# A change to a kernel

A Trainium2 kernel in raw Bass. Each change is traced through the code before it is run; then its result is given, and at the end why.

## The inputs

From the reference program:

~~~python
kernel_name = 'mk_seq_postln_d1_jaxref_r4_864b27'
_drawn_inputs = setup_inputs
def setup_inputs(seed: int=0):
    np.random.seed(seed)
    _w = jnp.asarray
    def _L0_attn_setup():
        import jax, jax.numpy as jnp
        import numpy as np
        B, L, DM = (4, 512, 256)
        key = jax.random.key(seed)
        ks = jax.random.split(key, 13)
        n = lambda k, shape, s=1.0: jax.random.normal(k, shape, dtype=jnp.float32) * s
        W_SCALE = 0.02
        K_SCALE = 0.02
        return {'u': n(ks[0], (B, L, DM)), 'Wq': n(ks[1], (DM, DM), W_SCALE), 'bq': n(ks[2], (DM,), W_SCALE), 'Wk': n(ks[3], (DM, DM), W_SCALE), 'bk': n(ks[4], (DM,), W_SCALE), 'Wv': n(ks[5], (DM, DM), W_SCALE), 'bv': n(ks[6], (DM,), W_SCALE), 'k_kernel': n(ks[7], (DM, L), K_SCALE), 'k_D': n(ks[8], (DM,)), 'ssm_kernel': n(ks[9], (DM, L), K_SCALE), 'D': n(ks[10], (DM,)), 'Wo': n(ks[11], (DM, DM), W_SCALE), 'bo': n(ks[12], (DM,), W_SCALE)}
    _L0_attn_in = _L0_attn_setup()
    def _L0_ffn_setup():
        import jax, jax.numpy as jnp
        import numpy as np
        import math
        BETA = 0.9
        THRESHOLD = 1.0
        NUM_STEPS = 5
        ALPHA = 2.0
        @jax.custom_vjp
        def spike_fn(u):
            return (u > 0).astype(u.dtype)
        def _spike_fwd(u):
            return (spike_fn(u), u)
        def _spike_bwd(u, g):
            s = jnp.pi / 2.0 * ALPHA * u
            return (g * (ALPHA / 2.0) / (1.0 + s * s),)
        spike_fn.defvjp(_spike_fwd, _spike_bwd)
        key = jax.random.key(seed)
        k1, k2, k3 = jax.random.split(key, 3)
        n_embd = 256
        x = jax.random.normal(k1, (4, 512, n_embd), dtype=jnp.float32)
        W_fc = jax.random.normal(k2, (4 * n_embd, n_embd), dtype=jnp.float32) / math.sqrt(n_embd)
        W_proj = jax.random.normal(k3, (n_embd, 4 * n_embd), dtype=jnp.float32) / math.sqrt(4 * n_embd)
        return {'x': x, 'W_fc': W_fc, 'W_proj': W_proj}
    _L0_ffn_in = _L0_ffn_setup()
    _d = {'L0_attn_u': _L0_attn_in['u'], 'L0_attn_Wq': _L0_attn_in['Wq'], 'L0_attn_bq': _L0_attn_in['bq'], 'L0_attn_Wk': _L0_attn_in['Wk'], 'L0_attn_bk': _L0_attn_in['bk'], 'L0_attn_Wv': _L0_attn_in['Wv'], 'L0_attn_bv': _L0_attn_in['bv'], 'L0_attn_k_kernel': _L0_attn_in['k_kernel'], 'L0_attn_k_D': _L0_attn_in['k_D'], 'L0_attn_ssm_kernel': _L0_attn_in['ssm_kernel'], 'L0_attn_D': _L0_attn_in['D'], 'L0_attn_Wo': _L0_attn_in['Wo'], 'L0_attn_bo': _L0_attn_in['bo'], 'L0_ffn_W_fc': _L0_ffn_in['W_fc'], 'L0_ffn_W_proj': _L0_ffn_in['W_proj']}
    _x0 = _d['L0_attn_u']
    _d['L0_attn_u'] = jax.random.normal(jax.random.fold_in(jax.random.key(seed), 1), (16, 512, 256), dtype=_x0.dtype)
    del _x0
    return _d
def setup_inputs(seed=0):
    import zlib
    import numpy as np
    out = dict(_drawn_inputs(seed))
    spreads = {}
    factors = {'L0_attn_bq': 8.0,
     'L0_attn_bk': 8.0,
     'L0_attn_bv': 8.0,
     'L0_attn_k_kernel': 5.25,
     'L0_attn_k_D': 2.704,
     'L0_attn_ssm_kernel': 5.227}
    for name, (base, spread) in spreads.items():
        noise = np.random.default_rng([zlib.crc32(name.encode()), seed]).standard_normal(out[name].shape)
        drawn = base * np.exp(spread * noise) if base else spread * noise
        out[name] = jnp.asarray(drawn.astype(out[name].dtype))
    for name, factor in factors.items():
        out[name] = (out[name] * factor).astype(out[name].dtype)
    return out
~~~

## The kernel

This version passes the check below. Parts that the changes do not touch are left out, as marked.

~~~python
from contextlib import ExitStack
import concourse.bass as bass
from concourse import mybir
ALU = mybir.AluOpType
ACT = mybir.ActivationFunctionType
F32 = mybir.dt.float32
F16 = mybir.dt.float16
BF16 = mybir.dt.bfloat16
I32 = mybir.dt.int32
AX = mybir.AxisListType
P = 128
B, L, D, F = 16, 512, 256, 1024
NI = L // P
DT = D // P
FT = F // P
TOK = B * L
COL = NI * B
CH = 32
NC = D // CH
G = 8
GPC = CH // G
NG = D // G
HG = G // 2
HP = P // 2
ROWS = P + D * 2 * L
# ... lines 26 to 29 left out
cW, cK1, cK2, cF, cP, cH, cLK, cLV, cBK, cBV, cL1 = range(11)
# ... lines 31 to 33 left out
    one, beta = np.float32(1.0), np.float32(0.9)
# ... lines 35 to 53 left out
def build(nc, uT, u, wcat, wk_n, wv_n, bias, bo, k1, k2, kd1, kd2, woT, wf_n, wfT, wpT, out):
    theta = spike_thresholds()
    STAIRS = 2 * len(theta)
    w16_dram = nc.dram_tensor("w16_dram", [P, NC, 2, DT * 3 * CH], F16, kind="Internal").ap()
    kpad_dram = nc.dram_tensor("kpad_dram", [2, 2, ROWS], F16, kind="Internal").ap()
    with ExitStack() as ctx:
        def sb(name, shape, dt):
            return ctx.enter_context(nc.sbuf_tensor(name, shape, dt))
        def sem(name):
            return ctx.enter_context(nc.semaphore(name))
        qy = sb("qy", [P, D * COL], F32)
        ident = sb("ident", [P, P], F32)
        st = sb("st", [P, 16], F32)
# ... lines 67 to 75 left out
        tmp1 = sb("tmp1", [P, 16], F32)
# ... lines 77 to 83 left out
        at = [0]
        def part(kb, shape, dt, pattern=None, **dims):
# ... lines 86 to 97 left out
        causal = part(0.25, None, F16)
        zeros = part(0.25, None, F16)
        bias_b = part(3, None, F32, "p (c s d) -> p c s d", c=NC, s=3)
        T = part(6 * 8, None, F16, "p (k c a n) -> p k c a n", k=6, c=HG, a=2)
        at[0] = 0
        w16 = part(6, None, F16, "p (c a x) -> p c a x", c=NC, a=2)
        at[0] = kv_at
        k_st = part(8, None, F32, "p (c t n) -> p c t n", c=2, t=DT)
        ksplit = part(8, None, F16, "p (c t a n) -> p c t a n", c=2, t=DT, a=2)
        w_st = part(6, None, F32, "p (c x) -> p c x", c=NC)
        wn_st = part(4, None, F32, "p (c t n) -> p c t n", c=2, t=DT)
        kd_st = part(0.25, None, F32)[:, 0:2 * DT].rearrange("p (c t) -> p c t", c=2)
        at[0] = 0
        wf16 = part(8, None, F16, "p (a t n) -> p a t n", a=2, t=DT)
        wp16 = part(8, None, F16, "p (a t n) -> p a t n", a=2, t=FT)
        wo = part(2, None, F32, "p (t n) -> p t n", t=DT)
        bo_b = part(1, None, F32)
        stage_at = at[0]
        wf_nat = part(8, None, F32, "p (t n) -> p t n", t=FT)
        wf_st = part(8, None, F32, "p (t n) -> p t n", t=DT)
        wp_st = part(8, None, F32, "p (t n) -> p t n", t=FT)
        junk = part(8, None, F32)
        at[0] = stage_at
        hh = part(8, None, F32, "p (r n) -> p r n", r=4)
        h16 = part(16, None, F16, "p (a f n) -> p a f n", a=2, f=FT)
        yT = part(4, None, F32, "p (t n) -> p t n", t=DT)
        rb = part(4, None, F32, "p (i n) -> p i n", i=NI)
        ub = part(8, None, F32, "p (r i n) -> p r i n", r=2, i=NI)
        yst = part(8, None, F32, "p (r i n) -> p r i n", r=2, i=NI)
        x1 = part(8, None, F32, "p (r i n) -> p r i n", r=2, i=NI)
        x16 = part(8, None, F16, "p (r a t n) -> p r a t n", r=2, a=2, t=DT)
        rl = part(16, None, F32, "p (r n) -> p r n", r=FT)
        cnt = part(2, None, BF16)
        x2 = part(4, None, F32, "p (i n) -> p i n", i=NI)
        ob = part(8, None, F32, "p (r i n) -> p r i n", r=2, i=NI)
        bst = part(0.25, None, F32)[:, 0:48].rearrange("p (s i n) -> p s i n", s=2, i=NI)
        mv = part(0.25, None, F32)[:, 0:16].rearrange("p (s i n) -> p s i n", s=2, i=NI)
# ... lines 135 to 137 left out
        ps = ctx.enter_context(nc.psum_tensor("ps", [P, 8, 512], F32))
# ... lines 139 to 141 left out
        PT = ps[:, 0:2, :]
        PW = ps[:, 2:4, :]
        PH = ps[:, 4:6, :]
        PD = ps[:, 6:8, :]
        ld_k, ld_w, ld_f, ld_b = sem("ld_k"), sem("ld_w"), sem("ld_f"), sem("ld_b")
        ld_u = [sem(f"ld_u{n}") for n in range(NU)]
        kpad_zero, kpad_hi, kpad_lo, kpad_out = sem("kpad_zero"), sem("kpad_hi"), sem("kpad_lo"), sem("kpad_out")
        id_zero, id_done = sem("id_zero"), sem("id_done")
        st_done, gm_done, um_done, gu_done = sem("st_done"), sem("gm_done"), sem("um_done"), sem("gu_done")
        squares = sem("squares")
        vlink = sem("vlink")
        scales1, scales2 = sem("scales1"), sem("scales2")
# ... lines 154 to 160 stand in the diff
        proj, proj_read = sem("proj"), sem("proj_read")
        ktmp_ready, k_hi, k_lo = sem("ktmp_ready"), sem("k_hi"), sem("k_lo")
        kv_ready, kv_hi, kv_lo = sem("kv_ready"), sem("kv_hi"), sem("kv_lo")
        y_ready = sem("y_ready")
        ld_wo = sem("ld_wo")
        ld_t = [sem(f"ld_t{n}") for n in range(2)]
        ub_ready, yst_ready = sem("ub_ready"), sem("yst_ready")
        y_turned, yT_ready, wo_done, r_ready = sem("y_turned"), sem("yT_ready"), sem("wo_done"), sem("r_ready")
        ve_ready = [sem(f"ve_ready{n}") for n in range(2)]
        rs_ready, nm_ready, x1_ready = sem("rs_ready"), sem("nm_ready"), sem("x1_ready")
        rs2_ready, nm2_ready, ob_ready = sem("rs2_ready"), sem("nm2_ready"), sem("ob_ready")
        x_turned, x_hi, x_lo = sem("x_turned"), sem("x_hi"), sem("x_lo")
        up_done, rl_ready, hh_ready = sem("up_done"), sem("rl_ready"), sem("hh_ready")
        h_hi, h_lo = sem("h_hi"), sem("h_lo")
        down_done, stair, x2_ready = sem("down_done"), sem("stair"), sem("x2_ready")
        sum_ready, sum2_ready = sem("sum_ready"), sem("sum2_ready")
        moments = [sem(f"moments{n}") for n in range(2)]
        st2_done, gm2_done, scales3 = sem("st2_done"), sem("gm2_done"), sem("scales3")
        stored = [sem(f"stored{n}") for n in range(2)]
        block = ctx.enter_context(nc.Block())
        GC = G * COL
        HC = HG * COL
        ust = qy[:, :].rearrange("p (t n) -> p t n", t=DT)
        def quarter_of(a, quarter):
            return a.rearrange("p (d i b) -> p b i d", d=CH, i=NI)[:, 4 * quarter:4 * quarter + 4]
        def dense(a):
# ... lines 187 to 192 stand in the diff
                for s in range(PAIR):
                    step(s, pair * PAIR, True)
            last = (NC // 2 - 1) * PAIR
            for s in range(PAIR):
                step(s, last, s < GPC)
        @block.sync
        def _(sp):
            for c, k in enumerate((k1, k2)):
                sp.dma_start(k_st[:, c], k.rearrange("(t p) n -> p t n", p=P)).then_inc(ld_k, 16)
            sp.dma_start(w_st, wcat).then_inc(ld_w, 16)
            for c, w in enumerate((wk_n, wv_n)):
                sp.dma_start(wn_st[:, c], w.rearrange("(t p) n -> p t n", p=P)).then_inc(ld_w, 16)
            for n in range(NU):
                sp.dma_start(ust[:, :, n * UP:(n + 1) * UP],
                             uT.rearrange("(t p) n -> p t n", p=P)[:, :, n * UP:(n + 1) * UP]).then_inc(ld_u[n], 16)
            sp.wait_ge(kpad_out, 96)
            def load_windows(conv, half, g):
# ... lines 210 to 217 stand in the diff
                             w16_dram[:, bass.ds(chunk, 1)].rearrange("p c a x -> p (c a x)")
                             ).then_inc(ld_wcur[r], 16)
            for conv, g in ((0, 0), (0, 1), (1, 0)):
                for half in range(2):
                    load_windows(conv, half, g)
            sp.wait_ge(w16_out, 16)
            load_w(0, 0)
            load_w(1, 1)
            for s in range(NG):
                chunk = s // GPC + 2
                if s % GPC == 0 and chunk < NC:
                    sp.wait_ge(proj, GPC * (chunk - 1))
                    load_w(chunk, chunk % 2)
                if s + 2 < NG:
                    for half in range(2):
                        sp.wait_ge(c1_half, 2 * s + half + 1)
                        load_windows(0, half, s + 2)
                if s:
# ... lines 236 to 250 stand in the diff
                sp.wait_ge(ob_ready, b + 1)
                sp.dma_start(out[bass.ds(b * NI, NI)].rearrange("i p n -> p i n"), ob[:, r]).then_inc(stored[r], 16)
            load_u(0, 0)
            load_u(1, 1)
            with sp.Fori(0, B // 2 - 1) as pair:
                for r in range(2):
                    b = pair * 2 + r
                    sp.wait_ge(r_ready, b + 1)
# ... lines 259 to 262 left out
            for r in range(2):
                sp.wait_ge(stored[r], 16 * (B // 2))
        @block.scalar
        def _(act):
# ... lines 267 to 269 left out
            act.dma_start(bias_b.rearrange("p c s d -> p (c s d)"), bias.partition_broadcast(P)).then_inc(ld_b, 16)
            act.wait_ge(scales1, 1)
            for c in range(2):
                nc.scalar.activation(ksplit[:, c, :, 0], k_st[:, c], ACT.Copy,
                                     scale=s1[:, cK1 + c:cK1 + c + 1]).then_inc(kpad_hi, 1)
            nc.scalar.activation(w16[:, :, 0], w_st, ACT.Copy, scale=s1[:, cW:cW + 1]).then_inc(w_hi, 1)
# ... lines 276 to 287 left out
            act.wait_ge(w16_out, 16)
            for n in range(NU):
                nc.scalar.activation(u16[:, 0, :, n * UP:(n + 1) * UP], ust[:, :, n * UP:(n + 1) * UP], ACT.Copy,
                                     scale=s2[:, 0:1]).then_inc(u_hi, 1)
            def k_part(quarter, r, n):
# ... lines 293 to 314 stand in the diff
            def y_turn(i):
                act.wait_ge(y_turned, i + 1)
                nc.scalar.activation(yT, PT, ACT.Copy).then_inc(yT_ready, 1)
            def norm(half, i, r):
                src, dst = (rb, x1[:, r]) if half == 0 else (x2, ob[:, r])
                act.wait_ge((nm_ready, nm2_ready)[half], i + 1)
                for j in range(NI):
                    last = nc.scalar.activation(dst[:, j], src[:, j], ACT.Identity, bias=nm[:, half, j:j + 1],
                                                scale=rs[:, half, j:j + 1])
                last.then_inc((x1_ready, ob_ready)[half], 1)
            def x_turn(i, r):
                act.wait_ge(x_turned, i + 1)
                nc.scalar.activation(x16[:, r, 0], PT, ACT.Copy, scale=X1S).then_inc(x_hi, 1)
            def hidden_relu(i, f):
                act.wait_ge(up_done, i * FT + f + 1)
                if not isinstance(i, int) or i >= 1:
                    act.wait_ge(hh_ready, i * FT + f - FT + 1)
                nc.scalar.activation(rl[:, f], PH[:, f % 2], ACT.Relu, scale=al[:, 4:5]).then_inc(rl_ready, 1)
            def hidden_hi(i, f):
                act.wait_ge(hh_ready, i * FT + f + 1)
                nc.scalar.activation(h16[:, 0, f], hh[:, f % 4], ACT.Copy).then_inc(h_hi, 1)
            def body(i, r, first, last):
                if not last:
                    y_turn(i + 1)
                if not first:
                    act.wait_ge(down_done, i * 2)
                for f in range(FT + 4):
                    if f < FT:
# ... lines 343 to 345 left out
                if not first:
                    act_store_wait(i, r)
                    norm(1, i - 1, 1 - r)
                if not last:
                    norm(0, i + 1, 1 - r)
                    x_turn(i + 1, 1 - r)
            def act_store_wait(i, r):
                if isinstance(i, int):
# ... lines 354 to 366 left out
            with act.Fori(1, B // 2 - 1) as pair:
                stored_turn[1] = pair
                body(pair * 2 + 1, 1, False, False)
                stored_turn[0] = pair
                body(pair * 2 + 2, 0, False, False)
            body(B - 1, 1, False, True)
            act.wait_ge(stored[1], 16 * (B // 2 - 1))
            norm(1, B - 1, 1)
        @block.gpsimd
        def _(pool):
            nc.gpsimd.memset(ident[:, :], 0.0).then_inc(id_zero, 1)
            nc.gpsimd.memset(zeros, 0.0).then_inc(kpad_zero, 1)
# ... lines 379 to 384 stand in the diff
            nc.gpsimd.affine_select(out=causal, in_=causal, compare_op=ALU.is_ge, fill=0.0,
                                    base=0, pattern=[[1, P]], channel_multiplier=-1).then_inc(id_done, 1)
            pool.wait_ge(st_done, 1)
            nc.gpsimd.partition_all_reduce(gm[:, 0:NST], st[:, 0:NST], P, bass.bass_isa.ReduceOp.max
                                           ).then_inc(gm_done, 1)
            pool.wait_ge(um_done, 1)
            nc.gpsimd.partition_all_reduce(gu[:, :], um[:, NU:NU + 1], P, bass.bass_isa.ReduceOp.max
# ... lines 392 to 396 left out
            def step(s, base, more):
                pool.wait_ge(kv_hi, base + s + 1)
                nc.gpsimd.tensor_tensor(kv16[:, s % 2, 1], vbuf[:, s // GPC, group_of(s):group_of(s) + GC],
                                        kv16[:, s % 2, 0], ALU.subtract).then_inc(kv_lo, 1)
                if more:
                    k_part(s % GPC, (s // GPC + 1) % 2, base + s + GPC)
            for quarter in range(GPC):
                k_part(quarter, 0, quarter)
            phase1(pool, step)
            pool.wait_ge(st2_done, 1)
            nc.gpsimd.partition_all_reduce(gm[:, cF:cF + 3], st[:, cF:cF + 3], P, bass.bass_isa.ReduceOp.max
                                           ).then_inc(gm2_done, 1)
            ysrc = qy[:, :].rearrange("p (d i b) -> p i d b", d=D, i=NI)
            def gather(i, r):
                if not isinstance(i, int):
                    pool.wait_ge(y_turned, i - 1)
                nc.gpsimd.tensor_copy(yst[:, r], ysrc[:, :, :, bass.ds(i, 1)].rearrange("p i d b -> p i (d b)")
                                      ).then_inc(yst_ready, 1)
            def add_bo(i, r, nth):
                pool.wait_ge(ld_t[r], 16 * nth)
                nc.gpsimd.tensor_tensor(ub[:, r], ub[:, r],
                                        bo_b[:, 0:D].unsqueeze(1).to_broadcast([P, NI, D]), ALU.add
                                        ).then_inc(ub_ready, 1)
            def h_part(i, f):
                pool.wait_ge(h_hi, i * FT + f + 1)
                nc.gpsimd.tensor_tensor(h16[:, 1, f], hh[:, f % 4], h16[:, 0, f], ALU.subtract).then_inc(h_lo, 1)
            def root(half, i):
                pool.wait_ge((r_ready, x2_ready)[half], i + 1)
                nc.gpsimd.tensor_tensor(ve[:, half], mv[:, half, :, 1], eps[:, :], ALU.add
                                        ).then_inc(ve_ready[half], 1)
# ... lines 427 to 437 stand in the diff
            def body(i, r, nth, left):
                for f in range(FT):
                    h_part(i, f)
                if left:
                    root(0, i + 1)
                if left > 1:
                    gather(i + 2, r)
                    add_bo(i + 2, r, nth)
                root(1, i)
            with pool.Fori(0, B // 2 - 1) as pair:
                body(pair * 2, 0, pair + 2, 2)
                body(pair * 2 + 1, 1, pair + 2, 2)
# ... lines 450 to 452 left out
        def _(pe):
            def project(quarter, r, n, pieces=None):
                if pieces is not None:
                    pe.wait_ge(u_lo, pieces)
                if not isinstance(n, int) or n >= 1:
                    pe.wait_ge(proj_read, n)
                for b in range(4 * quarter, 4 * quarter + 4):
                    for i in range(NI):
                        o = PA[:, b % 4, i * P:i * P + 3 * CH]
                        tok = b * L + i * P
                        k = 0
                        for t in range(DT):
                            for x, w in ((0, 0), (0, 1), (1, 0)):
                                last = nc.tensor.matmul(o, u16[:, x, t, tok:tok + P],
                                                        wcur[:, r, w, t],
                                                        start=(k == 0), stop=(k == 3 * DT - 1))
                                k += 1
# ... lines 470 to 476 stand in the diff
                        for delta in range(NI):
                            cols = (NI - delta) * B
                            for tp, xp in ((0, 0), (0, 1), (1, 0)):
                                win = T[:, 4 + half if conv else s % 2 * 2 + half, c, tp]
                                last = nc.tensor.matmul(out[:, ch * COL + delta * B:(ch + 1) * COL],
                                                        win[:, delta * P:(delta + 1) * P],
                                                        data(xp, ch)[:, 0:cols],
                                                        start=(k == 0), stop=(k == 3 * NI - 1))
                                k += 1
                    last.then_inc(done, 1)
            pe.wait_ge(ld_wcur[0], 16)
            for quarter in range(GPC):
                project(quarter, 0, quarter, (quarter + 1) * NU // GPC)
            def conv1(s, g, k_ready):
                pe.wait_ge(k_lo, k_ready)
                if not isinstance(g, int) or g >= 2:
                    pe.wait_ge(kv_ready, g - 1)
                convolve(0, PC1[:, s % 2], lambda a, ch: k16[:, s // GPC, a,
                                                             group_of(s) + ch * COL:group_of(s) + (ch + 1) * COL],
                         s, g + 1, c1_half)
            def conv2(s, g):
                pe.wait_ge(kv_lo, g + 1)
                if not isinstance(g, int) or g >= 2:
                    pe.wait_ge(y_ready, g - 1)
                convolve(1, PC2[:, s % 2], lambda a, ch: kv16[:, s % 2, a, ch * COL:(ch + 1) * COL],
                         s, g + 1, c2_half)
            def step(s, base, more, first=False):
                g = base + s
                conv1(s, g, base + (s // GPC + 1) * GPC)
                if more:
                    if s % GPC == 0:
                        pe.wait_ge(ld_wcur[(s // GPC + 1) % 2], (chunk_reg[0] + s // GPC + 1) * 16)
                    project(s % GPC, (s // GPC + 1) % 2, g + GPC)
                if not first:
                    conv2((s - 1) % PAIR, g - 1)
            chunk_reg = [0]
            for s in range(PAIR):
                step(s, 0, True, s == 0)
            with pe.Fori(1, NC // 2 - 1) as pair:
                chunk_reg[0] = pair
                for s in range(PAIR):
                    step(s, pair * PAIR, True)
            chunk_reg[0] = NC // 2 - 1
            for s in range(PAIR):
                step(s, NG - PAIR, s < GPC)
            conv2(PAIR - 1, NG - 1)
            def turn(src, done):
                for i in range(NI):
                    for t in range(DT):
                        last = nc.tensor.transpose(PT[:, t, i * P:(i + 1) * P], src[:, i, t * P:(t + 1) * P],
                                                   ident[:, :])
                last.then_inc(done, 1)
            def turn_y(i, r):
                pe.wait_ge(yst_ready, i + 1)
                if not isinstance(i, int) or i >= 1:
                    pe.wait_ge(x_lo, i)
                    pe.wait_ge(x_hi, i)
                turn(yst[:, r], y_turned)
            def project_out(i):
                pe.wait_ge(yT_ready, i + 1)
                if not isinstance(i, int) or i >= 1:
                    pe.wait_ge(r_ready, i)
                for j in range(NI):
                    for t in range(DT):
                        last = nc.tensor.matmul(PW[:, j // 2, (j % 2) * D:(j % 2 + 1) * D], yT[:, t, j * P:(j + 1) * P],
                                                wo[:, t], start=(t == 0), stop=(t == DT - 1))
                last.then_inc(wo_done, 1)
            def turn_x(i, r):
                pe.wait_ge(x1_ready, i + 1)
                turn(x1[:, r], x_turned)
            def up(i, r):
                pe.wait_ge(x_hi, i + 1)
                pe.wait_ge(x_lo, i + 1)
                for f in range(FT):
                    if not (isinstance(i, int) and i == 0 and f < 2):
                        pe.wait_ge(rl_ready, i * FT + f - 1)
                    k = 0
                    for t in range(DT):
                        for w, x in ((0, 0), (0, 1), (1, 0)):
                            last = nc.tensor.matmul(PH[:, f % 2], wf16[:, w, t, f * P:(f + 1) * P], x16[:, r, x, t],
# ... lines 557 to 594 stand in the diff
                body(pair * 2 + 2, 0, False)
            body(B - 1, 1, True)
        @block.vector
        def _(dve):
            links = [0]
            def link(ins):
                links[0] += 1
                ins.then_inc(vlink, 1)
                dve.wait_ge(vlink, links[0])
            def pow2(dst, inv, src, tmp):
                link(nc.vector.tensor_scalar(tmp, src, 1e-12, None, ALU.max))
                link(nc.vector.tensor_scalar(tmp.bitcast(I32), tmp.bitcast(I32), 0x7F800000, None, ALU.bitwise_and))
                link(nc.vector.tensor_scalar(dst.bitcast(I32), tmp.bitcast(I32), -1.0, float(268 << 23),
                                             ALU.mult, ALU.add))
                link(nc.vector.tensor_scalar(inv.bitcast(I32), dst.bitcast(I32), -1.0, float(254 << 23),
                                             ALU.mult, ALU.add))
            link(nc.vector.memset(st[:, :], 0.0))
            dve.wait_ge(ld_k, 64)
            for c in range(2):
                tap0 = k_st[:, c, :, 0:1].rearrange("p t o -> p (t o)")
                link(nc.vector.tensor_tensor(tap0, tap0, kd_st[:, c], ALU.add))
            def max_abs(dst, src, axis=AX.XY):
                link(nc.vector.tensor_reduce(dst, src, axis, ALU.max, apply_absolute_value=True))
            def max_of_row_sums(col, src, n):
                link(nc.vector.tensor_reduce(tmp1[:, 0:n], src, AX.X, ALU.add, apply_absolute_value=True))
                max_abs(st[:, col:col + 1], tmp1[:, 0:n], AX.X)
            for c in range(2):
                max_abs(st[:, cK1 + c:cK1 + c + 1], k_st[:, c])
            max_of_row_sums(cL1, k_st[:, 0], DT)
            dve.wait_ge(ld_w, 48)
            max_abs(st[:, cW:cW + 1], w_st)
# ... lines 626 to 628 left out
            for col, s in ((cBK, 0), (cBV, 1)):
                max_abs(st[:, col:col + 1], bias_b[:, :, s])
            dve.wait_ge(vlink, links[0])
            nc.vector.tensor_copy(st[:, NST:NST + 1], st[:, 0:1]).then_inc(st_done, 1)
            dve.wait_ge(gm_done, 1)
            pow2(s1[:, 0:3], i1[:, 0:3], gm[:, 0:3], tmp1[:, 0:3])
            nc.vector.memset(st[:, cF:cF + 3], 0.0).then_inc(scales1, 1)
            for c in range(2):
                dve.wait_ge(kpad_hi, c + 1)
                nc.vector.scalar_tensor_tensor(ksplit[:, c, :, 1], k_st[:, c], s1[:, cK1 + c:cK1 + c + 1],
                                               ksplit[:, c, :, 0], ALU.mult, ALU.subtract).then_inc(kpad_lo, 1)
            for n in range(NU):
                dve.wait_ge(ld_u[n], 16)
                max_abs(um[:, n:n + 1], ust[:, :, n * UP:(n + 1) * UP])
                if n == 0:
                    dve.wait_ge(w_hi, 1)
                    nc.vector.scalar_tensor_tensor(w16[:, :, 1], w_st, s1[:, cW:cW + 1], w16[:, :, 0],
                                                   ALU.mult, ALU.subtract).then_inc(w_lo, 1)
            nc.vector.tensor_reduce(um[:, NU:NU + 1], um[:, 0:NU], AX.X, ALU.max).then_inc(um_done, 1)
            dve.wait_ge(gu_done, 1)
            link(nc.vector.tensor_copy(m2[:, 0:1], gu[:, :]))
            link(nc.vector.tensor_scalar(tmp1[:, 0:1], gu[:, :], gm[:, cLV:cLV + 1], gm[:, cBV:cBV + 1],
                                         ALU.mult, ALU.add))
            link(nc.vector.tensor_scalar(m2[:, 1:2], gu[:, :], gm[:, cLK:cLK + 1], gm[:, cBK:cBK + 1],
                                         ALU.mult, ALU.add))
            link(nc.vector.tensor_scalar(m2[:, 2:3], m2[:, 1:2], gm[:, cL1:cL1 + 1], tmp1[:, 0:1],
                                         ALU.mult, ALU.mult))
            pow2(s2[:, :], i2[:, :], m2[:, 0:3], tmp1[:, 0:3])
            uw = al[:, 1:2]
            link(nc.vector.tensor_tensor(uw, i2[:, 0:1], i1[:, cW:cW + 1], ALU.mult))
            nc.vector.tensor_tensor(al[:, 0:1], uw, s2[:, 1:2], ALU.mult)
            link(nc.vector.tensor_scalar(tmp1[:, 0:1], s2[:, 2:3], i2[:, 1:2], i1[:, cK1:cK1 + 1], ALU.mult, ALU.mult))
            link(nc.vector.tensor_tensor(al[:, 2:3], tmp1[:, 0:1], uw, ALU.mult))
            nc.vector.tensor_scalar(al[:, 3:4], i2[:, 2:3], i1[:, cK2:cK2 + 1], uw, ALU.mult, ALU.mult)
            nc.vector.tensor_scalar(bias_b[:, :, 1:3], bias_b[:, :, 1:3], s2[:, 0:1], s1[:, cW:cW + 1],
                                    ALU.mult, ALU.mult)
            nc.vector.tensor_scalar(bias_b[:, :, 0], bias_b[:, :, 0], s2[:, 1:2], None, ALU.mult
                                    ).then_inc(scales2, 1)
            dve.wait_ge(scales2, 1)
            def split_u(n):
                dve.wait_ge(u_hi, n + 1)
                cols = slice(n * UP, (n + 1) * UP)
                nc.vector.scalar_tensor_tensor(u16[:, 1, :, cols], ust[:, :, cols], s2[:, 0:1], u16[:, 0, :, cols],
                                               ALU.mult, ALU.subtract).then_inc(u_lo, 1)
            def read_projection(quarter, r, n, chunk):
                dve.wait_ge(proj, n + 1)
                if not isinstance(n, int) or n >= 2:
                    dve.wait_ge(k_lo, n - 1)
                tiles = PA.rearrange("p b (i x) -> p (b i) x", i=NI)
                kt = ktmp[:, quarter % 2].rearrange("p (m d) -> p m d", d=CH)
                for s, dst in ((0, kt), (1, quarter_of(vbuf[:, r], quarter)),
                               (2, quarter_of(qy[:, bass.ds(chunk * CH * COL, CH * COL)], quarter))):
                    bb = bias_b[:, bass.ds(chunk, 1), s].to_broadcast([P, 4 * NI, CH])
                    src = tiles[:, :, s * CH:(s + 1) * CH]
                    if s == 0:
                        nc.vector.scalar_tensor_tensor(dst, src, al[:, 0:1], bb, ALU.mult, ALU.add
                                                       ).then_inc(ktmp_ready, 1)
                    else:
# ... lines 687 to 692 stand in the diff
                if quarter == 0:
                    dve.wait_ge(u_lo, 2)
                if quarter:
                    read_projection(quarter - 1, 0, quarter - 1, 0)
            read_projection(GPC - 1, 0, GPC - 1, 0)
            def times_v(s, g, n):
                dve.wait_ge(c1_half, 2 * g + 2)
                dve.wait_ge(proj_read, n)
                v = vbuf[:, s // GPC, group_of(s):group_of(s) + GC]
                nc.vector.scalar_tensor_tensor(v, PC1[:, s % 2], al[:, 2:3], v, ALU.mult, ALU.mult
                                               ).then_inc(kv_ready, 1)
            def times_q(s, g):
                dve.wait_ge(c2_half, 2 * g + 2)
# ... lines 706 to 731 stand in the diff
                for s in range(PAIR):
# ... lines 733 to 747 stand in the diff
            b32 = srh[:, :].bitcast(I32)
            link(nc.vector.tensor_scalar(b32, s1[:, cH:cH + 1].bitcast(I32), 1, None, ALU.logical_shift_right))
            link(nc.vector.tensor_scalar(b32, b32, float(127 << 22), None, ALU.add))
            link(nc.vector.tensor_scalar(b32, b32, 0x7F800000, None, ALU.bitwise_and))
            link(nc.vector.tensor_scalar(al[:, 4:5], srh[:, :], i1[:, cF:cF + 1], 1.0 / X1S, ALU.mult, ALU.mult))
            link(nc.vector.tensor_scalar(tmp1[:, 0:1], srh[:, :], srh[:, :], s1[:, cP:cP + 1], ALU.mult, ALU.mult))
# ... lines 754 to 766 stand in the diff
                    last = nc.vector.bn_stats(bst[:, half, j], src[:, j])
                last.then_inc(moments[half], 1)
                dve.wait_ge(moments[half], i + 1)
                nc.vector.memset(cell[:, half:half + 1], 0.0)
                for j in range(NI):
                    last = nc.vector.bn_aggr(mv[:, half, j], bst[:, half, j])
                last.then_inc((r_ready, x2_ready)[half], 1)
            def norm_shift(half, i):
                dve.wait_ge((rs_ready, rs2_ready)[half], i + 1)
                nc.vector.scalar_tensor_tensor(nm[:, half], mv[:, half, :, 0], -1.0, rs[:, half], ALU.mult, ALU.mult
                                               ).then_inc((nm_ready, nm2_ready)[half], 1)
            def first_sum(i, r):
                dve.wait_ge(wo_done, i + 1)
                dve.wait_ge(ub_ready, i + 1)
                if not isinstance(i, int) or i >= 1:
# ... lines 782 to 786 left out
            def split_x(i, r):
                dve.wait_ge(x_hi, i + 1)
                nc.vector.scalar_tensor_tensor(x16[:, r, 1], PT, X1S, x16[:, r, 0], ALU.mult, ALU.subtract
                                               ).then_inc(x_lo, 1)
            def square(i, f):
                dve.wait_ge(rl_ready, i * FT + f + 1)
                if not (isinstance(i, int) and i == 0 and f < 4):
                    dve.wait_ge(h_lo, i * FT + f - 3)
                nc.vector.tensor_tensor(hh[:, f % 4], rl[:, f], rl[:, f], ALU.mult).then_inc(hh_ready, 1)
            def spikes(i, half):
                dve.wait_ge(down_done, i * 2 + half + 1)
                y, c = PD[:, half], cnt[:, half * 512:(half + 1) * 512]
                for n in range(len(theta)):
                    if n == 0:
                        ins = nc.vector.tensor_scalar(c, y, th[:, 0:1], None, ALU.is_gt)
                    else:
                        dve.wait_ge(stair, i * STAIRS + half * len(theta) + n)
                        ins = nc.vector.scalar_tensor_tensor(c, y, th[:, n:n + 1], c, ALU.is_gt, ALU.add)
                    ins.then_inc(stair, 1)
            def second_sum(i, r, first):
                dve.wait_ge(stair, i * STAIRS + STAIRS)
                if not first:
                    dve.wait_ge(ob_ready, i)
                nc.vector.scalar_tensor_tensor(x2.rearrange("p i n -> p (i n)"), cnt, 1.0 / len(theta),
                                               x1[:, r].rearrange("p i n -> p (i n)"), ALU.mult, ALU.add
# ... lines 812 to 815 left out
            def body(i, r, first, last):
                for f in range(FT):
                    square(i, f)
                    if f == 0 and not first:
                        norm_shift(1, i - 1)
                if not last:
                    first_sum(i + 1, 1 - r)
                spikes(i, 0)
                if not last:
                    split_x(i + 1, 1 - r)
                spikes(i, 1)
                second_sum(i, r, first)
            body(0, 0, True, False)
            with dve.Fori(0, B // 2 - 1) as pair:
                body(pair * 2 + 1, 1, False, False)
# ... lines 831 to 857 left out
~~~

## The check

Each version is built for the chip and then run in the instruction-level simulator with its race detector on. The run must end, and the outputs must be finite and agree with the reference within bounds. A version can fail by a data race, a semaphore race, a deadlock, NaN or inf, wrong values, a read of memory that it has not written, or a refusal by the build. The simulator fills memory that was never written with NaN and refuses most reads of bytes that still belong to an earlier tile.

## Change 1, to the kernel above

~~~diff
--- before.py
+++ after.py
@@ -154,7 +154,9 @@
         w_hi, w_lo, f_hi, f_lo = sem("w_hi"), sem("w_lo"), sem("f_hi"), sem("f_lo")
         u_hi, u_lo = sem("u_hi"), sem("u_lo")
         t_in = [sem(f"t_in{n}") for n in range(6)]
+        t_zero = sem("t_zero")
         c1_masked, c2_masked = sem("c1_masked"), sem("c2_masked")
+        c1_copied, c2_copied = sem("c1_copied"), sem("c2_copied")
         c1_half, c2_half = sem("c1_half"), sem("c2_half")
         w16_out = sem("w16_out")
         ld_wcur = [sem(f"ld_wcur{r}") for r in range(2)]
@@ -187,6 +189,9 @@
             return a.rearrange("p (b i d) -> p b i d", b=4, i=NI)
         def group_of(s):
             return (s % GPC) * GC
+        def shifted(slot):
+            t = T[:, slot].rearrange("p c a n -> p (c a) n")
+            return t[HP:P, :, HP:L], t[0:HP, :, 0:L - HP]
         PAIR = 2 * GPC
         def phase1(eng, step):
             with eng.Fori(0, NC // 2 - 1) as pair:
@@ -210,8 +215,8 @@
                 row = HG * 2 * L
                 first = kpad_dram[conv, 0, P + (2 * g + half) * row:]
                 slot = 4 + half if conv else g % 2 * 2 + half
-                sp.dma_start(T[:, slot].rearrange("p c a n -> p (c a n)"),
-                             bass.AP(first.tensor, first.offset, [[ROWS - HP, 2], [-1, HP], [1, row]])
+                sp.dma_start(T[0:HP, slot].rearrange("p c a n -> p (c a n)"),
+                             bass.AP(first.tensor, first.offset, [[ROWS, 1], [-1, HP], [1, row]])
                              ).then_inc(t_in[slot], 16)
             def load_w(chunk, r):
                 sp.dma_start(wcur[:, r].rearrange("p a t x -> p (a t x)"),
@@ -236,15 +241,15 @@
                     for half in range(2):
                         sp.wait_ge(c2_half, 2 * s + half - 1)
                         load_windows(1, half, s)
-                if s == NG - GPC + 1:
+                if s == NG - GPC:
                     sp.wait_ge(proj, GPC * NC)
                     sp.dma_start(wf_nat, wf_n.rearrange("(t p) n -> p t n", p=P)).then_inc(ld_f, 16)
+                if s == NG - GPC + 1:
                     sp.dma_start(wf_st, wfT.rearrange("(t p) n -> p t n", p=P)).then_inc(ld_f, 16)
+                if s == NG - GPC + 2:
                     sp.dma_start(wp_st, wpT.rearrange("(t p) n -> p t n", p=P)).then_inc(ld_f, 16)
-                    sp.dma_start(wo, woT.rearrange("(t p) n -> p t n", p=P)).then_inc(ld_wo, 16)
-                    sp.dma_start(bo_b[:, 0:D], bo.partition_broadcast(P)).then_inc(ld_wo, 16)
-            sp.wait_ge(f_lo, 2)
-            sp.wait_ge(y_ready, NG)
+            sp.dma_start(wo, woT.rearrange("(t p) n -> p t n", p=P)).then_inc(ld_wo, 16)
+            sp.dma_start(bo_b[:, 0:D], bo.partition_broadcast(P)).then_inc(ld_wo, 16)
             def load_u(b, r):
                 sp.dma_start(ub[:, r], u[bass.ds(b * NI, NI)].rearrange("i p n -> p i n")).then_inc(ld_t[r], 16)
             def store(b, r):
@@ -293,22 +298,34 @@
                 act.wait_ge(ktmp_ready, n + 1)
                 nc.scalar.activation(quarter_of(k16[:, r, 0], quarter), dense(ktmp[:, quarter % 2]), ACT.Copy
                                      ).then_inc(k_hi, 1)
-            def step(s, base, more):
+            def copy_windows(g):
+                for half in range(2):
+                    act.wait_ge(c2_masked, 2 * g + half + 1)
+                    nc.scalar.activation(*shifted(4 + half), ACT.Copy).then_inc(c2_copied, 1)
+            def step(s, base, more, first=False):
                 act.wait_ge(kv_ready, base + s + 1)
                 nc.scalar.activation(kv16[:, s % 2, 0], vbuf[:, s // GPC, group_of(s):group_of(s) + GC], ACT.Copy
                                      ).then_inc(kv_hi, 1)
+                if not first:
+                    copy_windows(base + s - 1)
                 if more:
                     k_part(s % GPC, (s // GPC + 1) % 2, base + s + GPC)
-                if isinstance(base, int) and s == PAIR - 2:
-                    act.wait_ge(ld_f, 48)
-                    for t in range(FT):
-                        nc.scalar.activation(junk[:, t * D:(t + 1) * D], wf_nat[:, t], ACT.Square,
-                                             accum_out=tmp1[:, 8 + t:9 + t]).then_inc(squares, 1)
             act.wait_ge(kpad_out, 96)
             act.wait_ge(w_lo, 1)
             for quarter in range(GPC):
                 k_part(quarter, 0, quarter)
-            phase1(act, step)
+            for s in range(PAIR):
+                step(s, 0, True, s == 0)
+            with act.Fori(1, NC // 2 - 1) as pair:
+                for s in range(PAIR):
+                    step(s, pair * PAIR, True)
+            for s in range(PAIR):
+                step(s, NG - PAIR, s < GPC)
+            act.wait_ge(ld_f, 48)
+            for t in range(FT):
+                nc.scalar.activation(junk[:, t * D:(t + 1) * D], wf_nat[:, t], ACT.Square,
+                                     accum_out=tmp1[:, 8 + t:9 + t]).then_inc(squares, 1)
+            copy_windows(NG - 1)
             act.wait_ge(scales3, 1)
             nc.scalar.activation(wf16[:, 0], wf_st, ACT.Copy, scale=s1[:, cF:cF + 1]).then_inc(f_hi, 1)
             nc.scalar.activation(wp16[:, 0], wp_st, ACT.Copy, scale=s1[:, cP:cP + 1]).then_inc(f_hi, 1)
@@ -379,6 +396,7 @@
             nc.gpsimd.memset(causal, 1.0).then_inc(id_zero, 1)
             nc.gpsimd.memset(half_neg[:, :], -0.5).then_inc(id_zero, 1)
             nc.gpsimd.memset(eps[:, :], EPS).then_inc(id_zero, 1)
+            nc.gpsimd.memset(T[HP:P].rearrange("p k c a n -> p (k c a) n")[:, :, 0:HP], 0.0).then_inc(t_zero, 1)
             pool.wait_ge(id_zero, 4)
             nc.gpsimd.affine_select(out=ident[:, :], in_=ident[:, :], compare_op=ALU.not_equal, fill=1.0,
                                     base=0, pattern=[[-1, P]], channel_multiplier=1).then_inc(id_done, 1)
@@ -427,11 +445,10 @@
                 pool.wait_ge(ve_ready[half], i + 1)
                 nc.gpsimd.tensor_tensor(rs[:, half], ve[:, half], half_neg[:, :], ALU.pow
                                         ).then_inc((rs_ready, rs2_ready)[half], 1)
+            pool.wait_ge(ld_wo, 32)
+            add_bo(0, 0, 1)
             pool.wait_ge(y_ready, NG)
-            pool.wait_ge(ld_wo, 32)
-            pool.wait_ge(f_lo, 2)
             gather(0, 0)
-            add_bo(0, 0, 1)
             gather(1, 1)
             root(0, 0)
             add_bo(1, 1, 1)
@@ -470,7 +487,7 @@
                 last.then_inc(proj, 1)
             def convolve(conv, out, data, s, nth, done):
                 for half in range(2):
-                    pe.wait_ge((c1_masked, c2_masked)[conv], 2 * nth + half - 1)
+                    pe.wait_ge((c1_copied, c2_copied)[conv], 2 * nth + half - 1)
                     for c in range(HG):
                         ch = half * HG + c
                         k = 0
@@ -557,38 +574,44 @@
                                                     start=(k == 0), stop=(k == 3 * DT - 1))
                             k += 1
                     last.then_inc(up_done, 1)
+            def down_part(i, j, f, h, w, first, last):
+                return nc.tensor.matmul(PD[:, j // 2, (j % 2) * D:(j % 2 + 1) * D],
+                                        h16[:, h, f, j * P:(j + 1) * P], wp16[:, w, f], start=first, stop=last)
+            def down_first(i):
+                if not isinstance(i, int) or i >= 1:
+                    pe.wait_ge(stair, i * STAIRS)
+                for f in range(FT):
+                    pe.wait_ge(h_hi, i * FT + f + 1)
+                    for j in (0, 2):
+                        for w in range(2):
+                            down_part(i, j, f, 0, w, f == 0 and w == 0, False)
+                for f in range(FT):
+                    pe.wait_ge(h_lo, i * FT + f + 1)
+                    for j in (0, 2):
+                        down_part(i, j, f, 1, 0, False, f == FT - 1)
             def down(i, j):
-                if j == 0:
-                    pe.wait_ge(h_lo, (i + 1) * FT)
-                    pe.wait_ge(h_hi, (i + 1) * FT)
-                    if not isinstance(i, int) or i >= 1:
-                        pe.wait_ge(stair, i * STAIRS)
-                k = 0
                 for f in range(FT):
                     for h, w in ((0, 0), (0, 1), (1, 0)):
-                        last = nc.tensor.matmul(PD[:, j // 2, (j % 2) * D:(j % 2 + 1) * D],
-                                                h16[:, h, f, j * P:(j + 1) * P], wp16[:, w, f],
-                                                start=(k == 0), stop=(k == 3 * FT - 1))
-                        k += 1
-                if j % 2:
-                    last.then_inc(down_done, 1)
+                        last = down_part(i, j, f, h, w, f == 0 and (h, w) == (0, 0), f == FT - 1 and h == 1)
+                last.then_inc(down_done, 1)
             def body(i, r, last):
                 if not last:
                     turn_y(i + 1, 1 - r)
                 up(i, r)
                 if not last:
                     project_out(i + 1)
-                for j in range(NI):
-                    down(i, j)
-                    if j == 2 and not last:
-                        turn_x(i + 1, 1 - r)
+                down_first(i)
+                down(i, 1)
+                if not last:
+                    turn_x(i + 1, 1 - r)
+                down(i, 3)
             pe.wait_ge(id_done, 1)
+            turn_y(0, 0)
             pe.wait_ge(ld_wo, 32)
+            project_out(0)
+            turn_x(0, 0)
             pe.wait_ge(f_lo, 2)
             pe.wait_ge(f_hi, 2)
-            turn_y(0, 0)
-            project_out(0)
-            turn_x(0, 0)
             body(0, 0, False)
             with pe.Fori(0, B // 2 - 1) as pair:
                 body(pair * 2 + 1, 1, False)
@@ -687,6 +710,8 @@
                         last = nc.vector.tensor_tensor(dst, src.rearrange("p (b i) d -> p b i d", i=NI),
                                                        bb.rearrange("p (b i) d -> p b i d", i=NI), ALU.add)
                 last.then_inc(proj_read, 1)
+            dve.wait_ge(id_done, 2)
+            dve.wait_ge(t_zero, 1)
             for quarter in range(GPC):
                 for n in range(quarter * NU // GPC, (quarter + 1) * NU // GPC):
                     split_u(n)
@@ -706,26 +731,35 @@
                 q = qy[:, bass.ds(g * GC, GC)]
                 nc.vector.scalar_tensor_tensor(q, PC2[:, s % 2], al[:, 3:4], q, ALU.mult, ALU.mult
                                                ).then_inc(y_ready, 1)
-            def mask(conv, s, g):
+            def mask(conv, s, g, half):
+                slot = 4 + half if conv else s % 2 * 2 + half
+                dve.wait_ge(t_in[slot], 16 * (g + 1) if conv else 8 * (g - s % 2) + 16)
+                tri = T[0:HP, slot].rearrange("p c a n -> p (c a) n")[:, :, 0:HP]
+                nc.vector.tensor_tensor(tri, tri, causal[0:HP, 0:HP].unsqueeze(1).to_broadcast([HP, 2 * HG, HP]),
+                                        ALU.mult).then_inc((c1_masked, c2_masked)[conv], 1)
+            def windows1(s, g):
                 for half in range(2):
-                    slot = 4 + half if conv else s % 2 * 2 + half
-                    dve.wait_ge(t_in[slot], 16 * (g + 1) if conv else 8 * (g - s % 2) + 16)
-                    tri = T[:, slot].rearrange("p c a n -> p (c a) n")[:, :, 0:P]
-                    nc.vector.tensor_tensor(tri, tri, causal.unsqueeze(1).to_broadcast([P, 2 * HG, P]), ALU.mult
-                                            ).then_inc((c1_masked, c2_masked)[conv], 1)
+                    mask(0, s, g, half)
+                for half in range(2):
+                    dve.wait_ge(c1_masked, 2 * g + half + 1)
+                    nc.vector.tensor_copy(*shifted(s % 2 * 2 + half)).then_inc(c1_copied, 1)
+            def windows2(s, g):
+                for half in range(2):
+                    mask(1, s, g, half)
             def step(s, base, more, chunk, first=False):
                 g = base + s
-                mask(0, s, g)
                 if not (first and s < 2):
                     times_q((s - 2) % PAIR, g - 2)
+                if not (isinstance(base, int) and g == NG - 1):
+                    windows1((s + 1) % PAIR, g + 1)
                 times_v(s, g, base + (s // GPC + 1) * GPC)
+                if not (first and s == 0):
+                    windows2(s, g - 1)
                 if more:
                     if s % GPC == 0 and not (first and s == 0):
                         dve.wait_ge(kv_lo, g)
                     read_projection(s % GPC, (s // GPC + 1) % 2, g + GPC, chunk + s // GPC + 1)
-                if not (first and s == 0):
-                    mask(1, s, g - 1)
-            dve.wait_ge(id_done, 2)
+            windows1(0, 0)
             for s in range(PAIR):
                 step(s, 0, True, 0, True)
             with dve.Fori(1, NC // 2 - 1) as pair:
@@ -733,15 +767,14 @@
                     step(s, pair * PAIR, True, pair * 2)
             for s in range(PAIR):
                 step(s, NG - PAIR, s < GPC, NC - 2)
-                if s == PAIR - 2:
-                    dve.wait_ge(ld_f, 48)
-                    max_abs(st[:, cF:cF + 1], wf_st)
-                    max_abs(st[:, cP:cP + 1], wp_st)
-                    dve.wait_ge(squares, FT)
-                    max_abs(tmp1[:, 0:1], tmp1[:, 8:16], AX.X)
-                    nc.vector.tensor_scalar(st[:, cH:cH + 1], tmp1[:, 0:1], float(D) * 1.001, None, ALU.mult
-                                            ).then_inc(st2_done, 1)
-            mask(1, 0, NG - 1)
+            dve.wait_ge(ld_f, 48)
+            max_abs(st[:, cF:cF + 1], wf_st)
+            max_abs(st[:, cP:cP + 1], wp_st)
+            dve.wait_ge(squares, FT)
+            max_abs(tmp1[:, 0:1], tmp1[:, 8:16], AX.X)
+            nc.vector.tensor_scalar(st[:, cH:cH + 1], tmp1[:, 0:1], float(D) * 1.001, None, ALU.mult
+                                    ).then_inc(st2_done, 1)
+            windows2(0, NG - 1)
             times_q(PAIR - 2, NG - 2)
             dve.wait_ge(gm2_done, 1)
             pow2(s1[:, 3:6], i1[:, 3:6], gm[:, 3:6], tmp1[:, 0:3])
@@ -754,13 +787,13 @@
             for n, edge in enumerate(theta):
                 last = nc.vector.tensor_scalar(th[:, n:n + 1], tmp1[:, 0:1], edge, None, ALU.mult)
             last.then_inc(scales3, 1)
-            times_q(PAIR - 1, NG - 1)
             dve.wait_ge(f_hi, 1)
             nc.vector.scalar_tensor_tensor(wf16[:, 1], wf_st, s1[:, cF:cF + 1], wf16[:, 0],
                                            ALU.mult, ALU.subtract).then_inc(f_lo, 1)
             dve.wait_ge(f_hi, 2)
             nc.vector.scalar_tensor_tensor(wp16[:, 1], wp_st, s1[:, cP:cP + 1], wp16[:, 0],
                                            ALU.mult, ALU.subtract).then_inc(f_lo, 1)
+            times_q(PAIR - 1, NG - 1)
             def norm_factors(half, i, src):
                 dve.wait_ge((sum_ready, sum2_ready)[half], i + 1)
                 for j in range(NI):
~~~

### Trace

1. Hunks in order.
- Semaphores `t_zero`, `c1_copied`, `c2_copied` are added.
- `shifted(slot)` returns (T partitions 64..127, columns 64..511) and (T partitions 0..63, columns 0..447).
- `load_windows` fills only T[0:64].
- The sync tail spreads the weight loads over s = 28, 29, 30, moves `wo`/`bo_b` after the loop, and drops the waits on `f_lo` and `y_ready` before `load_u`.
- ACT gains `copy_windows`, its loop is unrolled at both ends, and the squares move after step 31.
- Pool memsets T[64:128], columns 0..63. `add_bo(0,0,1)` moves ahead of `y_ready`, and its `f_lo` wait goes.
- PE waits on the copied semaphores. `down` is split into `down_first` (j = 0, 2) and `down` (j = 1, 3). The `f_lo`/`f_hi` waits move after `turn_x(0, 0)`.
- DVE masks only 64x64, copies the conv1 windows, runs `windows1` one step ahead, and moves the weight statistics and the last `times_q`.

2. Window values. The new source AP has [-1, 64], [1, 4096], so T[p, n] = k[n-p] for p < 64. Only n < p is foreign there, which lies inside columns 0..63. `causal[0:HP, 0:HP]` is 1 where n-p >= 0, so the mask covers it. For partition 64+p the wanted value is k[n-64-p], which is T[p, n-64] for n >= 64 and zero for n < 64. The copy supplies the first and the memset the second. The old second block started 64 elements lower, the same mapping. Sizes: 1x64x4096 against 64x(4x2x512) = 64x4096.

3. Operand legality. `*shifted(...)` gives destination then source, [64, 8, 448] on both sides, fp16 in SBUF, from partition 0 to partition 64. The Trainium skill's two-input quadrant hazard for VectorE concerns two SBUF tensor inputs; a copy has one. The mask's two inputs both start at partition 0. The memset is [64, 48, 64] on GpSimd in SBUF.

4. Could the early memset hit staging data? `causal`, `zeros` and `bias_b` precede T, and `kv_at` is set before them. The k/w staging from `kv_at` is 26.25 KiB and live at the same time as the early writes to `causal`, `zeros` and `bias_b`. Staging reaching T would have to cross those three, which the early writes exclude. DVE waits `t_zero` before `windows1(0, 0)`. PE sees it through `c1_copied`, and for conv2 through `c2_masked` then `c2_copied`.

5. Window ordering. In `windows1` both masks increment `c1_masked` to 2g+1 and 2g+2, and the copy of each half waits 2g+half+1. The lower half's DMA is covered by the `t_in` wait: g=0 gives 16, g=1 gives 16, g=2 gives 32, g=31 gives 8*30+16 = 256, the 16th load of that slot. Is the upper half overwritten while PE reads it? The slot's reload waits `c1_half` 2s+half+1, and the copy comes after that load's `t_in`, so no. For conv2, the load waits `c2_half` 2(s-1)+half+1, then DVE masks, then ACT copies; the same chain closes it. PE's threshold 2(g+1)+half-1 = 2g+1+half matches both counters.

6. Deadlock, first trips. `windows1(0,0)`; step 0: `windows1(1,1)` uses preloaded slots 2 and 3, then `times_v(0)`. PE conv1(0) needs `c1_copied` 2, present. Step 1: `windows1(2,2)` needs the load of sync trip 0, which needs only conv1(0). Then `times_v(1)`, `windows2` for 0. ACT step 1 issues `kv_hi`, then copies conv2 window 0; PE step 1 conv2(0) proceeds.

7. Middle, DVE step g. `times_q(g-2)` needs conv2(g-2) in PE step g-1. That needs `c1_copied` for g-1 (DVE step g-2), `proj_read` g+3 (step g-2), `kv_lo` g-1, and ACT's copy for g-2, whose mask is in DVE step g-1. All lie earlier. `windows1(g+1)` needs sync trip g-1, hence conv1(g-1) and, through trip g-2, conv2(g-3). `times_v(g)` needs conv1(g), copied in step g-1. `windows2(g-1)` needs conv2(g-2), already awaited. ACT's `k_part(g+4)` stands behind `copy_windows(g-1)`, whose mask precedes `read_projection` in DVE step g. No cycle.

8. Buffers with one-step relations. `kv16[s%2]` is rewritten by ACT after `kv_ready` g+1; DVE waited `c2_half` for g-2 earlier in that step, so the old reader is finished. `PC1[s%2]` is guarded by `kv_ready` g-1, and the other `vbuf` buffer by `kv_lo` g.

9. End of phase 1. ACT runs 8 + 2x8 + 8 = 32 steps, copying windows 0..30, then 31. `windows1` is skipped at g = 31. DVE waits `ld_f` 48, then `squares`. Does ACT need something from DVE first? Its step 31 needs `kv_ready` 32 and mask 30, both in DVE step 31. It then squares before `copy_windows(31)`. DVE then runs `windows2(0, 31)`, which needs sync trip 31 after conv2(30), reachable. Pool reduces after `st2_done`. ACT copies window 31 before waiting `scales3`. `times_q(31)` after the two splits needs `c2_copied` 64, already obtainable. No cycle.

10. Weight staging at s = 28. `proj` 32 comes from PE step 27; trip 28 has already waited conv1(28). Is the overlay really u16? ACT waits `w16_out` before writing `u16`, and `w16` is at offset 0, consistent with u16 there; its 2x2x8192 fp16 is 64 KiB. The deciding layout lines are left out, but the printed order supports it. Overlay offsets: `wf16` 0-8, `wp16` 8-16, `wo` 16-18, `bo_b` 18-19, staging 19-43, `junk` 43-51, `ub` 51-59 KiB. `ub` meets neither staging nor live data once projections end. Dropping its two waits is harmless.

11. Pool without `f_lo`. `gather` writes `yst` at 59-67 KiB, clear of staging, and waits `y_ready` 32. DVE increments that after both `f_lo` splits anyway. `add_bo(0,0,1)` has `ld_wo` 32 and `ld_t[0]` 16.

12. PE start. `turn_y(0,0)` waits `yst_ready`, hence `y_ready` 32, so old PSUM readers are done. `project_out` waits `yT_ready`, so `turn_x` does not overwrite PT under ACT. `yT` and `rb` overlay `junk`, whose squares DVE awaited. `h16` overlays `wf_st`/`wp_st`; PE holds `f_lo` 2 and `f_hi` 2 before `up(0)`, and all h writes follow it.

13. Down projection. j=0 lies in PD bank 0, columns 0..255, and j=2 in bank 1. The Trainium skill's PSUM page says a start clears bits over the bank, not data; the two interleaved groups are in separate banks. j=0 is complete before j=1 starts, j=2 before j=3. Each group has 8x3 matmuls, one start, one stop. `down` is called twice, giving `down_done` 2i+1 and 2i+2. `spikes(i,0)` reads bank 0 while PE writes only bank 1. The first write waits `stair` i*STAIRS. h waits are i*FT+f+1 for both parts; ACT rewrites h16 only after `down_done` 2i. `turn_x` still follows the first `down_done`, so DVE's order spikes 0, `split_x`, spikes 1 still progresses.

14. No fault was found. The riskiest access is the upper half of T, now written by DVE or ACT; the waits on `c1_copied`/`c2_copied` in `convolve`, with the sync waits on `c1_half`/`c2_half`, close it. The forecast is a pass, with residual doubt from left-out layout lines.

Verdict before the run: it passes the check (chance of passing: 87 in 100).

### Result

The version was refused by the build.

~~~text
ValueError: I-66: neuron-cc cannot compile the DMA traced at kernel.py:218. Its source access pattern on kpad_dram is [[-1, 64], [1, 4096]] ([step, count] in elements, after Bass reshaped it to match the other side), starting at element 128. Dim 0 has a step of -1, and only a later dim may step backwards through DRAM. Issue one DMA for each step of dim 0, or copy in forward order and reorder afterwards (a matmul with a flipped identity reverses the partitions of finite values).
  line 889, in kernel: r = run_bass_kernel_spmd(nc, [ins], core_ids=[0])
~~~

## Trying a fix

The build refuses the DMA of `load_windows`. The message's step -1 and count 64 are `[-1, HP]`, its 4096 is `row` = 4*2*512, and element 128 is `P` for conv 0, g 0, half 0. The changed source begins with `[ROWS, 1]`; matching the other side drops that one-count dim, so `[-1, HP]` becomes dim 0. Before the change, `[ROWS - HP, 2]` kept a forward step there. The repair must deliver start - p to 64 partitions with a forward dim 0. The old second block read start - p from the second copy, so the copies likely agree. Two blocks of 32 then need step `ROWS - HP // 2`: partition 32a+q reads a*ROWS + start - 32a - q. One DMA per partition would change every `t_in` count. All windows use this one function.

~~~diff
--- before.py
+++ after.py
@@ -217,5 +217,6 @@
                 slot = 4 + half if conv else g % 2 * 2 + half
                 sp.dma_start(T[0:HP, slot].rearrange("p c a n -> p (c a n)"),
-                             bass.AP(first.tensor, first.offset, [[ROWS, 1], [-1, HP], [1, row]])
+                             bass.AP(first.tensor, first.offset,
+                                     [[ROWS - HP // 2, 2], [-1, HP // 2], [1, row]])
                              ).then_inc(t_in[slot], 16)
             def load_w(chunk, r):
~~~

Dim 0 now has a positive step and count 2, the shape of the version that passed. The 2x32x4096 source fills the 64x4096 destination, and one DMA still adds 16 to `t_in`. The second copy is now read from 32 elements back, so its last window reaches 32 elements further than before; those were likely written with the rest under `kpad_out` 96. The larger doubt is a fault later in the change that the refusal hid. Chance of passing: 82 in 100.

The patched version failed with a data race.

~~~text
RaceCondition: Serialization hazard (Pool instruction with Q7 core 4 writing SBUF partitions 64-79 then Pool instruction with Q7 core 0 writing SBUF partitions 64-79): the earlier instruction is Pool instruction #9 and engine Pool is only synchronized with Pool instructions through #4 when the current instruction issues; two Q7 cores both reading, or both writing, the same 16 SBUF partitions at the same time can corrupt data and hang the Pool engine (seen on trn2 hardware). Make the Pool engine wait for the earlier instruction's completion before it issues the current one.
Earlier instruction:
I-1130 :  PL Memset out=[dt.float32@eps_set:[[4, 128], [1, 4]]] mode=Const constant=925353388  update:S[id_zero]++1
Current instruction:
I-1131 :  PL Memset out=[dt.float16@arena_set+5200384:[[80384, 64], [512, 48], [1, 64]]] mode=Const constant=0  update:S[t_zero]++1
~~~

### A second try, on top of the first

The build now accepts the window DMA, so the first fault is gone; a data race that the refusal hid shows. In the message, core 4 belongs to the `eps` memset, over 128 partitions, and core 0 to the change's `T[HP:P]` memset. Pool counts cores from the operand's start partition, so starting at 64 gives partitions 64-79 to core 0. No wait lies between. The slip repeats after it: `affine_select` on `ident` waits `id_zero` 4, which does not count `t_zero`. Waits on both sides would do, but a memset over all 128 partitions gives each core its usual partitions and removes both pairs. It then also writes T[0:64], so `load_windows` must follow it: sync waits `t_zero` before the first load. The other printed Pool operands span 128 partitions.

~~~diff
--- before.py
+++ after.py
@@ -212,4 +212,5 @@
                              uT.rearrange("(t p) n -> p t n", p=P)[:, :, n * UP:(n + 1) * UP]).then_inc(ld_u[n], 16)
             sp.wait_ge(kpad_out, 96)
+            sp.wait_ge(t_zero, 1)
             def load_windows(conv, half, g):
                 row = HG * 2 * L
@@ -398,5 +399,5 @@
             nc.gpsimd.memset(half_neg[:, :], -0.5).then_inc(id_zero, 1)
             nc.gpsimd.memset(eps[:, :], EPS).then_inc(id_zero, 1)
-            nc.gpsimd.memset(T[HP:P].rearrange("p k c a n -> p (k c a) n")[:, :, 0:HP], 0.0).then_inc(t_zero, 1)
+            nc.gpsimd.memset(T.rearrange("p k c a n -> p (k c a) n")[:, :, 0:HP], 0.0).then_inc(t_zero, 1)
             pool.wait_ge(id_zero, 4)
             nc.gpsimd.affine_select(out=ident[:, :], in_=ident[:, :], compare_op=ALU.not_equal, fill=1.0,
~~~

Every core now keeps its own 16 partitions across the early Pool instructions, before and after the memset. The zeros in T[0:64] land before sync issues a window load, and the loads overwrite them. The new wait cannot deadlock: the memset stands before Pool's first wait. It takes the same columns as before, so no new overlay arises along the row. What remains is a later fault of the change that two early stops kept out of sight. Chance of passing: 80 in 100.

The patched version passed the check.

The run confirms the source pattern and the ordering together; no run tested the memset hunk without the added wait. It was not run on a chip. The patch cures both faults. It gives up a memset confined to the upper half and the freedom to load windows before that memset ends. That the two copies agree, and that copy 1's 32 further elements are written, were guesses at left-out lines; the passing run bears them out.

## Why change 1 failed

The deciding rule comes from the build: only a later dim may step backwards through DRAM. Before the change, the leading pair of copies kept the backward step in a later dim.

The second rule concerns Pool. In a compute instruction the Q7 cores are counted from the operand's start partition, and the Trainium skill's GPSIMD page says that consecutive Pool instructions are no barrier between cores. Before the change the printed Pool operands all started at partition 0, so every core was counted onto the same 16 partitions in each of them.

On a chip. The build refuses this version, so no program exists and nothing reaches a chip.

The trace in hindsight. Step 2's value mapping is right, but it went on to compare only element counts. Step 3, on operand legality, did not look at the DMA. The trace never asked why the old pattern led with `[ROWS - HP, 2]`, or what `[ROWS, 1]` leaves once a count-1 dim drops out. The exact rule came with the message.

Step 3 checked the shape, engine and memory of the new Pool memset, and step 4 whether it could hit staging data and how DVE and PE come to wait for `t_zero`. Neither compared its start partition with those of the Pool instructions on either side, nor looked for a wait between them. The operands and the waits are printed. Step 14's "No fault was found" is where the two misses show.

To carry over. When a change alters a DMA access pattern that steps backwards through DRAM, write the pattern as it is after matching the other side, without dims of count 1, and check the step of dim 0: a negative one is refused by the build. A seemingly redundant split over two copies may be there to keep the backward step in a later dim.

When a change adds or moves a Pool compute instruction whose operand starts at another partition than its neighbours' operands do, recount the cores from that start.
